# A change to a kernel

A Trainium2 kernel in raw Bass. Each change is traced through the code before it is run; then its result is given, and at the end why.

## The inputs

From the reference program:

~~~python
kernel_name = 'mk_gnn_preln_d4_gnn_r8_9b9afd'
~~~

The reference program's inputs, by name, type and shape:

~~~text
x: float32 [1250, 512]
src: int32 [20000]
dst: int32 [20000]
L0_gnn_W_l: float32 [512, 512]
L0_gnn_b_l: float32 [512]
L0_gnn_W_r: float32 [512, 512]
L0_gnn_gamma: float32 [512]
L0_gnn_beta: float32 [512]
L1_gnn_norm1_g: float32 [512]
L1_gnn_norm1_b: float32 [512]
L1_gnn_norm2_g: float32 [512]
L1_gnn_norm2_b: float32 [512]
L1_gnn_W_conv: float32 [512, 512]
L1_gnn_b_conv: float32 [512]
L1_gnn_Wq: float32 [512, 512]
L1_gnn_Wk: float32 [512, 512]
L1_gnn_Wv: float32 [512, 512]
L1_gnn_Wo: float32 [512, 512]
L1_gnn_proj: float32 [256, 64]
L2_gnn_Ws: float32 [8, 512, 64]
L2_gnn_Wb: float32 [8, 64]
L2_gnn_a_w: float32 [8, 128]
L2_gnn_a_b: float32 [8]
L3_gnn_W: float32 [512, 1536]
~~~

## The kernel

This version passes the check below. Parts that the changes do not touch are left out, as marked.

~~~python
from contextlib import ExitStack
import concourse.bass as bass
from concourse import mybir
ALU = mybir.AluOpType
ACT = mybir.ActivationFunctionType
AX = mybir.AxisListType.X
F32, BF16, F16 = mybir.dt.float32, mybir.dt.bfloat16, mybir.dt.float16
I32, I16 = mybir.dt.int32, mybir.dt.int16
RMAX = bass.bass_isa.ReduceOp.max
N, E, D = 1250, 20000, 512
TILES, ROWS = 10, 125
KD = D // 128
CHUNK = 125
PAIRS = E // (2 * CHUNK)
H, DH = 8, 64
VA = DH + 1
NPERF, MPERF = 256, 256
PB = NPERF // 128
# ... lines 19 to 25 stand in the diff
def wide_matmul(pe, ps, rows, lhsT, rhs, start, stop):
    for lo, hi in ((0, 512), (512, 1024), (1024, N)):
        mm = pe.matmul(ps[0:rows, lo:hi], lhsT, rhs[:, lo:hi], start=start, stop=stop)
    return mm
def block_at(ps, rows, t):
    at = 512 * (t // 4) + ROWS * (t % 4)
    return ps[0:rows, at:at + ROWS]
def blocks_out(copy, dst, ps, rows):
    banks = ps[0:rows, :].rearrange("p (b c) -> p b c", b=3)
    copy(dst[:, 0:1000].rearrange("p (b c) -> p b c", b=2), banks[:, 0:2, 0:500])
    return copy(dst[:, 1000:N], banks[:, 2, 0:250])
def gnn_program(nc, a, out, layers=4):
    ctx = ExitStack()
    with ctx:
        def sb(name, shape, dt=F32):
            return ctx.enter_context(nc.sbuf_tensor(name, shape, dt))
        def sem(name):
            return ctx.enter_context(nc.semaphore(name))
        x_nm = sb("x_nm", [128, TILES, D])
# ... lines 45 to 54 stand in the diff
        nbias = sb("nbias", [128, TILES])
        vec = sb("vec", [128, 8, KD])
        bl_c, ga0_c, be0_c, g1_c, b1_c, g2_c, b2_c, bc_c = [vec[:, i, :] for i in range(8)]
# ... lines 58 to 77 left out
        tcol = sb("tcol", [128, H, TILES])
        bcol = sb("bcol", [128, H, TILES])
        b08 = sb("b08", [128, H, TILES])
        b02 = sb("b02", [128, H, TILES])
        bst = sb("bst", [128, 2, TILES])
        mcol = sb("mcol", [128, 2, TILES])
        zcol = sb("zcol", [128, 2, TILES])
        ucol = sb("ucol", [128, 2, 2, TILES])
# ... lines 86 to 89 left out
        def region(off, shape, dt=F32):
            n = 1
            for s in shape:
                n *= s
            words = (n * SIZE[dt] + 3) // 4
            assert off + words <= AW, (off, words)
            v = arena[:, off:off + words]
            if dt != F32:
                v = v.bitcast(dt)
            if len(shape) == 2:
                v = v.rearrange("p (a b) -> p a b", a=shape[0])
            if len(shape) == 3:
                v = v.rearrange("p (a b c) -> p a b c", a=shape[0], b=shape[1])
            return v
# ... lines 104 to 143 left out
        w_row = [region(3750 + 2500 * i, [N]) for i in range(2)]
        prob = [region(7500 + 1250 * i, [N]) for i in range(2)]
        mask = region(10120, [TILES, N], BF16)
        v_aug = region(16370, [TILES, H, VA])
        score = [region(21570 + 1250 * i, [N]) for i in range(3)]
        wb_row = region(21570, [D])
        ab_row = region(22100, [H])
        ex2 = [region(25320 + 1250 * i, [N]) for i in range(2)]
        w_gat = region(27820, [KD, H, DH])
# ... lines 153 to 164 stand in the diff
        def acc_view(ps):
            return ps[0:ROWS, 0:1024].rearrange("p (u c) -> p u c", u=2)[:, :, 0:HEAD_HALF * VA].rearrange(
# ... lines 167 to 181 stand in the diff
            def __init__(self, eng, semaphore):
                self.eng, self.sem, self.base, self.n = eng, semaphore, 0, 0
            def __call__(self, ins):
                self.n += 1
                ins.then_inc(self.sem, 1)
                self.eng.wait_ge(self.sem, self.base + self.n)
        def phase_end(eng, n):
            eng.drain().then_inc(S["phase_done"], 1)
            eng.wait_ge(S["phase_done"], 5 * n)
        @block.sync
        def _(sp):
            col = "(k p) -> p k"
            sp.dma_start(e_raw[0:PAIRS, 0, :], a["dst"].rearrange("(p e) -> p e", p=PAIRS)).then_inc(S["edges_in"], 16)
            sp.dma_start(e_raw[0:PAIRS, 1, :], a["src"].rearrange("(p e) -> p e", p=PAIRS)).then_inc(S["edges_in"], 16)
            for t in range(0, TILES, 5):
                sp.dma_start(x_nm[0:ROWS, t:t + 5, :], a["x"].rearrange("(t p) f -> p t f", p=ROWS)[:, t:t + 5, :]).then_inc(S["x_in"], 16)
            with nc.allow_non_contiguous_dma(reason="feature vectors as columns, 4 bytes a partition"):
                for i, name in enumerate(["L0_gnn_b_l", "L0_gnn_gamma", "L0_gnn_beta", "L1_gnn_norm1_g",
                                          "L1_gnn_norm1_b", "L1_gnn_norm2_g", "L1_gnn_norm2_b", "L1_gnn_b_conv"]):
                    sp.dma_start(vec[:, i, :], a[name].rearrange(col, p=128)).then_inc(S["vec_in"], 16)
# ... lines 202 to 204 left out
            rows = "(k p) n -> p k n"
            phase_end(sp, 1)
            sp.dma_start(w_nat[0], a["L0_gnn_W_l"].rearrange(rows, p=128)).then_inc(S["w_in"], 16)
            sp.dma_start(w_nat[1], a["L0_gnn_W_r"].rearrange(rows, p=128)).then_inc(S["w_in"], 16)
            phase_end(sp, 2)
            sp.dma_start(w_a, a["L1_gnn_Wq"].rearrange(rows, p=128)).then_inc(S["w_in"], 16)
            sp.dma_start(w_b, a["L1_gnn_Wk"].rearrange(rows, p=128)).then_inc(S["w_in"], 16)
            sp.dma_start(wv, a["L1_gnn_Wv"].rearrange(rows, p=128)).then_inc(S["w_in"], 16)
            sp.dma_start(wo, a["L1_gnn_Wo"].rearrange(rows, p=128)).then_inc(S["w_in"], 16)
            phase_end(sp, 3)
            sp.dma_start(w_a, a["L1_gnn_W_conv"].rearrange(rows, p=128)).then_inc(S["w_in"], 16)
            phase_end(sp, 4)
            for k in range(KD):
                sp.dma_start(w_gat[:, k, :, :], a["L2_gnn_Ws"][:, 128 * k:128 * k + 128, :].rearrange("h p d -> p h d")).then_inc(S["w_in"], 16)
            sp.dma_start(wb_row, a["L2_gnn_Wb"].rearrange("h d -> (h d)").partition_broadcast(128)).then_inc(S["w_in"], 16)
            sp.dma_start(a_rows.rearrange("p h d -> p (h d)"), a["L2_gnn_a_w"].rearrange("h d -> (h d)").partition_broadcast(128)).then_inc(S["w_in"], 16)
            sp.dma_start(ab_row, a["L2_gnn_a_b"].partition_broadcast(128)).then_inc(S["w_in"], 16)
            phase_end(sp, 5)
            phase_end(sp, 6)
            w3 = a["L3_gnn_W"].rearrange(rows, p=128)
            sp.dma_start(w_k, w3[:, :, D:2 * D]).then_inc(S["w_in"], 16)
# ... lines 226 to 231 stand in the diff
        @block.gpsimd
# ... lines 233 to 245 stand in the diff
            done(pool.iota(down_row, pattern=[[-1, PAIRS]], base=PAIRS, **many))
            pool.iota(iota_h[:, :], pattern=[[1, N]], base=0, **many).then_inc(S["consts_set"], 1)
            for t in range(TILES):
                pool.wait_ge(S["counts_f32"], t + 1)
                pool.tensor_copy(cnt[0:ROWS, t, :], cnt_f[t % 2][0:ROWS, :]).then_inc(S["counts_i16"], 1)
            phase_end(pool, 1)
            def widen(base):
                for n in range(2 * TILES):
                    if n >= 2:
                        pool.wait_ge(S["cT_used"], base + n - 1)
                    pool.tensor_copy(cntT_f[n % 2][0:ROWS, :], cntT[0:ROWS, n % TILES, :]).then_inc(S["cT_f32"], 1)
            widen(0)
            pool.wait_ge(S["hT_made"], KD)
            pool.tensor_tensor(x_nm[0:ROWS, :, :], x_nm[0:ROWS, :, :], h_nm[0:ROWS, :, :], ALU.add).then_inc(S["x_plus_h"], 1)
# ... lines 260 to 266 left out
            for t in range(TILES):
# ... lines 268 to 270 left out
                for r in range(2):
                    m = pool.tensor_tensor(a_mul[0:ROWS, r, :, :], v_aug[0:ROWS, t, :, 0:DH],
                                           a_rows[0:ROWS, :, DH * r:DH * r + DH], ALU.mult)
                m.then_inc(S["wx_mul"], 1)
            phase_end(pool, 5)
# ... lines 276 to 284 stand in the diff
            def copy(dst, src, **k):
                return act.activation(dst, src, ACT.Copy, **k)
            for t in range(TILES + 1):
                if t < TILES:
                    act.wait_ge(S["tile_counted"], t + 1)
                    if t >= 2:
                        act.wait_ge(S["counts_i16"], t - 1)
                        act.wait_ge(S["counts_turning"], 3 * (t - 1))
                    copy(cnt_f[t % 2][0:ROWS, :], psW[t % 2][0:ROWS, 0:N], accum_out=deg_col[0:ROWS, t:t + 1]).then_inc(S["counts_f32"], 1)
                if t >= 1:
                    for r, (lo, hi) in enumerate(((0, 4), (4, 8), (8, 10))):
                        n = 3 * (t - 1) + r
                        act.wait_ge(S["counts_turning"], n + 1)
# ... lines 298 to 304 stand in the diff
                act.wait_ge(S["var_ready"], roots[0])
                act.activation(root[0:rows, 0:cols], var_eps[0:rows, 0:cols], ACT.Sqrt).then_inc(S["root_out"], 1)
            def relu_norm(l):
                take_root(ROWS, TILES)
                act.wait_ge(S["ln_ready"], l + 1)
                for t in range(TILES):
                    act.activation(h_nm[0:ROWS, t, :], x_nm[0:ROWS, t, :], ACT.Relu, bias=nbias[0:ROWS, t:t + 1],
                                   scale=rstd[0:ROWS, t:t + 1]).then_inc(S["h_made"], 1)
            phase_end(act, 1)
            relu_norm(0)
            for n in range(2 * KD):
                act.wait_ge(S["w_turned"], n + 1)
                w = (w_a, w_b)[n // KD]
                copy(w[:, n % KD, :], psS[n % 2][:, :]).then_inc(S["w_turn_read"], 1)
            for f in range(KD):
                act.wait_ge(S["y_full"], f + 1)
                act.activation(yT[:, f, :], psW[f % 2][:, 0:N], ACT.Identity, bias=bl_c[:, f:f + 1]).then_inc(S["y_out"], 1)
            take_root(128, KD)
            act.wait_ge(S["y_stats"], 1)
            for f in range(KD):
                act.activation(yT[:, f, :], yT[:, f, :], ACT.Relu, bias=shf[:, f:f + 1], scale=scl[:, f:f + 1]).then_inc(S["y_scaled"], 1)
            phase_end(act, 2)
            if layers >= 2:
                relu_norm(1)
                take_root(128, KD)
                for r in range(2):
                    act.wait_ge(S["qk_full"], r + 1)
                    act.mul(qkT[:, r, :], psW[r][:, 0:KD * NPERF], DH ** -0.25).then_inc(S["qk_out"], 1)
                act.wait_ge(S["proj_turned"], 1)
                copy(projT[:, :], psW[1][:, 1024:1024 + MPERF]).then_inc(S["proj_out"], 1)
# ... lines 335 to 347 left out
                for h in range(H):
                    act.wait_ge(S["qf_turned"], h + 1)
                    copy(qfT[:, h, :], psS[h % 2][:, :]).then_inc(S["qfT_out"], 1)
                act.wait_ge(S["at_turned"], 1)
                copy(attnT.rearrange("p k n -> p (k n)"), psW[0][:, 0:KD * NPERF]).then_inc(S["atT_out"], 1)
                act.wait_ge(S["o_full"], 1)
                copy(oT.rearrange("p k n -> p (k n)"), psW[1][:, 0:KD * NPERF]).then_inc(S["o_out"], 1)
                phase_end(act, 3)
                for f in range(KD):
                    act.wait_ge(S["conv_full"], f + 1)
                    act.activation(yT[:, f, :], psW[f % 2][:, 0:N], ACT.Relu, bias=bc_c[:, f:f + 1]).then_inc(S["conv_out"], 1)
                take_root(128, KD)
                act.wait_ge(S["y_stats"], 2)
                for f in range(KD):
                    act.activation(yT[:, f, :], yT[:, f, :], ACT.Identity, bias=shf[:, f:f + 1], scale=scl[:, f:f + 1]).then_inc(S["y_scaled"], 1)
            else:
                phase_end(act, 3)
            phase_end(act, 4)
            if layers >= 3:
                relu_norm(2)
# ... lines 368 to 378 stand in the diff
                def exps(h, b):
                    for t in range(TILES):
                        n = h * TILES + t
# ... lines 382 to 384 left out
                        else:
                            act.wait_ge(S["prob_made"], n - 1)
                        act.activation(ex2[t % 2][0:ROWS, :], score[t % 2][0:ROWS, :], ACT.Exp,
# ... lines 388 to 397 left out
            else:
                phase_end(act, 5)
            phase_end(act, 6)
# ... lines 401 to 432 stand in the diff
        @block.vector
# ... lines 434 to 439 stand in the diff
            dve.tensor_copy(e_f[0:PAIRS, :, :], e_raw[0:PAIRS, :, :]).then_inc(S["edges_f32"], 1)
            dve.wait_ge(S["edges_f32"], 1)
            dve.tensor_reduce(pair_mm[0:PAIRS, 0:1], e_f[0:PAIRS, 0, :], AX, ALU.max)
            dve.tensor_reduce(pair_mm[0:PAIRS, 1:2], e_f[0:PAIRS, 0, :], AX, ALU.min).then_inc(S["pair_bounds"], 1)
            dve.wait_ge(S["edges_turned"], 1)
            src = psS[0][0:ROWS, 0:4 * PAIRS].rearrange("e (s g p) -> e s p g", s=2, g=2)
            for s in range(2):
                c = dve.tensor_copy(e_col[0:ROWS, s, :, :], src[:, s, :, :])
# ... lines 448 to 455 left out
            lo, hi, tile_hi, n_pairs, incl, excl, rest = (bnd[:, i, :] for i in range(7))
# ... lines 457 to 477 left out
            for g in range(2):
                dve.sem_inc(S[f"hot{g}_free"], 1)
            for t in range(TILES):
                first, start, end = (dve.value_load(bounds_i[0:1, i * TILES + t:i * TILES + t + 1], min_val=m,
                                                    max_val=TILES * PAIRS - (1 - m) if i else PAIRS - 1)
                                     for i, m in ((0, 0), (1, 0), (2, 1)))
                with dve.Fori(start, end) as n:
                    k = nc.s_assert_within(n - start + first, 0, PAIRS - 1,
                                           skip_runtime_bounds_check_because="first + (end - start) <= PAIRS by construction")
                    for g in range(2):
                        dve.wait_ge(S[f"hot{g}_free"], n + 1)
                        ts(hot_src[g][0:ROWS, :], iota_h[0:ROWS, :], e_col[0:ROWS, 1, k, g:g + 1], None, ALU.is_equal)
                        ts(hot_dst[g][0:ROWS, 0:ROWS], iota_h[0:ROWS, t * ROWS:(t + 1) * ROWS],
                           e_col[0:ROWS, 0, k, g:g + 1], None, ALU.is_equal).then_inc(S[f"hot{g}_made"], 1)
            roots = [0]
            def rsqrt(dst, var):
                rows, cols = dst.shape
                ts(var_eps[0:rows, 0:cols], var, EPS, None, ALU.add).then_inc(S["var_ready"], 1)
                roots[0] += 1
                dve.wait_ge(S["root_out"], roots[0])
                done(dve.reciprocal(dst, root[0:rows, 0:cols]))
            def ln_stats(l):
# ... lines 500 to 508 left out
                stt(nbias[0:ROWS, :], mv[0:ROWS, :, 0], -1.0, rstd[0:ROWS, :], ALU.mult, ALU.mult).then_inc(S["ln_ready"], 1)
                for k in range(KD):
                    dve.wait_ge(S["h_turned"], KD * l + k + 1)
                    blocks_out(dve.tensor_copy, hT[:, k, :], psW[k % 2], 128).then_inc(S["hT_made"], 1)
# ... lines 513 to 525 left out
            def add_back(base):
                for t in range(TILES):
                    dve.wait_ge(S["z_turned"], base + t + 1)
                    tt(x_nm[0:ROWS, t, :], x_nm[0:ROWS, t, :], psS[t % 2][0:ROWS, :], ALU.add).then_inc(S["x_updated"], 1)
            def sums(h, b, layer, ps):
                dve.wait_ge(S["prob_used"], (layer * H + h + 1) * TILES)
                acc = acc_view(ps)
                rd = rden[0:ROWS, b, :]
                rd2 = rd.rearrange("p (u t) -> p u t", u=2)
                done(ts(rd2, acc[:, :, :, DH], TINY, None, ALU.max))
                done(dve.reciprocal(rd, rd))
# ... lines 537 to 542 stand in the diff
            dve.wait_ge(S["deg_rows"], 1)
            done(dve.reciprocal(rdeg_b, rdeg_b))
            done(ts(pos_b, pos_b, 1.0, None, ALU.min))
            phase_end(dve, 1)
            ln_stats(0)
            for k in range(KD):
                dve.wait_ge(S["cT_used"], TILES * (k // 2 + 1))
                tt(aggT[:, k, :], psW[k % 2][:, 0:N], rdeg_b, ALU.mult).then_inc(S["agg_read"], 1)
# ... lines 551 to 555 left out
            if layers >= 2:
# ... lines 557 to 564 left out
                tt(sq, qkT, qkT, ALU.mult).then_inc(S["sq_made"], 1)
# ... lines 566 to 575 left out
                stt(kbias[:, :, :], kdiag[:, :, :], -1.0, kmaxa[:, :].unsqueeze(2).to_broadcast([128, H, PB]),
                    ALU.mult, ALU.subtract).then_inc(S["kbias_set"], 1)
                for h in range(H):
                    dve.wait_ge(S["kf_exp"], h + 1)
                    ts(kf[:, h, :], kf[:, h, :], MPERF ** -0.5, KEPS, ALU.mult, ALU.add).then_inc(S["kf_made"], 1)
                for h in range(H):
                    dve.wait_ge(S["uq_full"], h + 1)
                    done(dve.tensor_reduce(qmax[:, h, :], psW[h % 2][:, 0:PB * MPERF].rearrange("p (b m) -> p b m", b=PB), AX, ALU.max))
                    stt(qbias[:, h, :], qdiag[:, h, :], -1.0, qmax[:, h, :], ALU.mult, ALU.subtract).then_inc(S["uq_max"], 1)
                for h in range(H):
                    dve.wait_ge(S["qf_exp"], h + 1)
                    ts(qf[:, h, :], qf[:, h, :], MPERF ** -0.5, KEPS, ALU.mult, ALU.add).then_inc(S["qf_made"], 1)
                for h in range(H):
                    dve.wait_ge(S["kv_full"], h + 1)
                    dve.tensor_copy(kv_perf[:, h, :, :], psW[h % 2][:, 0:PB * VA].rearrange("p (b d) -> p b d", b=PB)).then_inc(S["kv_out"], 1)
                for h in range(H):
# ... lines 592 to 595 left out
                    tt(attn[:, :, h * DH:(h + 1) * DH], at[:, :, 0:DH], pz[:, h, :].unsqueeze(2).to_broadcast([128, PB, DH]),
                       ALU.mult).then_inc(S["at_out"], 1)
                phase_end(dve, 3)
                for k in range(KD):
                    dve.wait_ge(S["cT_used"], 2 * TILES + TILES * (k // 2 + 1))
                    done(stt(aggT[:, k, :], psW[k % 2][:, 0:N], scl1[:, k:k + 1], rdeg_b, ALU.mult, ALU.mult))
                    stt(aggT[:, k, :], pos_b, shf1[:, k:k + 1], aggT[:, k, :], ALU.mult, ALU.add).then_inc(S["agg_read"], 1)
# ... lines 603 to 612 left out
            if layers >= 3:
                ln_stats(2)
                dve.wait_ge(S["w_in"], 16 * (7 + KD + 3))
                for t in range(TILES):
                    dve.wait_ge(S["wx_full"], t + 1)
                    tt(v_aug[0:ROWS, t, :, 0:DH], psS[t % 2][0:ROWS, :].rearrange("p (h d) -> p h d", h=H),
                       wb_row[0:ROWS, :].rearrange("p (h d) -> p h d", h=H), ALU.add).then_inc(S["wx_out"], 1)
                    dve.wait_ge(S["wx_mul"], t + 1)
                    dve.tensor_reduce(tcol[0:ROWS, :, t], a_mul[0:ROWS, 0, :, :], AX, ALU.add)
                    dve.tensor_reduce(bcol[0:ROWS, :, t], a_mul[0:ROWS, 1, :, :], AX, ALU.add).then_inc(S["ab_cols"], 1)
                dve.wait_ge(S["ab_cols"], TILES)
                tt(tcol[0:ROWS, :, :], tcol[0:ROWS, :, :], ab_row[0:ROWS, :].unsqueeze(2).to_broadcast([ROWS, H, TILES]), ALU.add)
                ts(b08[0:ROWS, :, :], bcol[0:ROWS, :, :], 0.8, None, ALU.mult)
# ... lines 626 to 634 stand in the diff
                        r = dve.tensor_tensor_reduce(junk[0:ROWS, t % 5, :], b_row[b][0:ROWS, :], mask[0:ROWS, t, :], 1.0, 2 * NEG,
                                                     ALU.add, ALU.max, mcol[0:ROWS, b, t:t + 1])
                        if t % 5 == 4:
                            done(r)
                            take_wait()
# ... lines 640 to 646 stand in the diff
                        n = h * TILES + t
                        if t < TILES:
                            stt(score[t % 2][0:ROWS, :], u_row[b][0:ROWS, :], b08[0:ROWS, h, t:t + 1], w_row[b][0:ROWS, :],
                                ALU.add, ALU.max).then_inc(S["score_made"], 1)
                        if t >= 1:
                            m = n - 1
                            dve.wait_ge(S["ex_made"], m + 1)
                            if not (isinstance(h, int) and h == 0 and t < 3):
                                dve.wait_ge(S["prob_used"], m - 1)
                            stt(prob[(t - 1) % 2][0:ROWS, :], ex2[(t - 1) % 2][0:ROWS, :], CAP, cntT[0:ROWS, t - 1, :],
                                ALU.min, ALU.mult).then_inc(S["prob_made"], 1)
# ... lines 658 to 661 left out
                per, first = 2 * (PREP_STEPS + SUM_STEPS), done.n
                with dve.Fori(0, H // 2 - 1) as g:
# ... lines 664 to 669 left out
                    sums(2 * g + 2, 0, 0, psW[1])
                assert done.n - first == per
                done.base, done.n = 0, first + per * (H // 2 - 1)
                tiles(H - 1, 1)
                sums(H - 1, 1, 0, psW[1])
            else:
                phase_end(dve, 5)
# ... lines 677 to 704 stand in the diff
        @block.tensor
# ... lines 706 to 711 stand in the diff
                for g in range(2):
                    at = (2 * s + g) * PAIRS
                    m = turn(psS[0][0:CHUNK, at:at + PAIRS], e_f[0:PAIRS, s, g * CHUNK:(g + 1) * CHUNK], PAIRS)
            m.then_inc(S["edges_turned"], 1)
            pe.wait_ge(S["pair_bounds"], 1)
            for r in range(2):
                m = turn(psS[1][0:1, r * PAIRS:(r + 1) * PAIRS], pair_mm[0:PAIRS, r:r + 1], PAIRS)
            m.then_inc(S["bounds_turned"], 1)
            pe.wait_ge(S["bounds_set"], 1)
            def turn_counts(t):
                pe.wait_ge(S["counts_f32"], t + 1)
                for r, (lo, hi) in enumerate(((0, 4), (4, 8), (8, 10))):
                    n = 3 * t + r
                    if n >= 2:
                        pe.wait_ge(S["counts_turn_read"], n - 1)
# ... lines 727 to 730 left out
                    m.then_inc(S["counts_turning"], 1)
            def zero_matmul(ps, start, stop):
                for lo, hi in ((0, 512), (512, 1024), (1024, N)):
                    mm = pe.matmul(ps[0:ROWS, lo:hi], zero_bf[:, 0:ROWS], zero_bf[:, 0:hi - lo], start=start, stop=stop)
                return mm
            for t in range(TILES):
                start, end = (pe.value_load(bounds_i[0:1, i * TILES + t:i * TILES + t + 1], min_val=i - 1,
                                            max_val=TILES * PAIRS) for i in (1, 2))
                if t >= 2:
                    pe.wait_ge(S["counts_f32"], t - 1)
# ... lines 741 to 743 left out
                with pe.Fori(start, end) as n:
                    for g in range(2):
                        pe.wait_ge(S[f"hot{g}_made"], n + 1)
                        wide_matmul(pe, psW[t % 2], ROWS, hot_dst[g][0:ROWS, 0:ROWS], hot_src[g][0:ROWS, :], False, False).then_inc(S[f"hot{g}_free"], 1)
                zero_matmul(psW[t % 2], False, True).then_inc(S["tile_counted"], 1)
                if t >= 1:
# ... lines 750 to 756 stand in the diff
                    m = pe.matmul(block_at(ps, 128, t), sel[:, t, :], row, start=True, stop=True)
                m.then_inc(signal, 1)
            spread(psW[0], row_sb[:, 0, :], S["deg_wide"])
# ... lines 760 to 769 left out
            def aggregate(base):
                for half in range(2):
                    if half == 1:
                        pe.wait_ge(S["agg_read"], (base // TILES // 2) * KD + 2)
                    for j in range(TILES):
                        n = half * TILES + j
                        pe.wait_ge(S["cT_f32"], base + n + 1)
# ... lines 777 to 781 left out
            def turn_back(base):
                for t in range(TILES):
                    if t >= 2:
                        pe.wait_ge(S["x_updated"], base + t - 1)
# ... lines 786 to 912 left out
            if layers >= 3:
# ... lines 914 to 916 left out
                for t in range(TILES):
                    if t >= 2:
                        pe.wait_ge(S["wx_out"], t - 1)
                    for k in range(KD):
                        m = pe.matmul(psS[t % 2][0:ROWS, :], hT[:, k, t * ROWS:(t + 1) * ROWS],
                                      w_gat[:, k, :, :].rearrange("p h d -> p (h d)"), start=(k == 0), stop=(k == KD - 1))
                    m.then_inc(S["wx_full"], 1)
                phase_end(pe, 5)
                def rows_wide(h, b):
# ... lines 926 to 937 stand in the diff
                    for r in range(2):
# ... lines 939 to 945 stand in the diff
                    acc = acc_view(ps)
                    for i in range(TILES):
                        m = pe.matmul(acc[:, i // HEAD_HALF, i % HEAD_HALF, :], prob[t % 2][0:ROWS, i * ROWS:(i + 1) * ROWS],
                                      v_aug[0:ROWS, t, h, :], start=(t == 0 and i % HEAD_HALF == 0), stop=(t == TILES - 1),
                                      skip_group_check=True)
# ... lines 951 to 957 stand in the diff
                with pe.Fori(0, H // 2 - 1) as g:
                    rows_wide(2 * g + 2, 0)
                    gat_sums(2 * g + 1)
# ... lines 961 to 966 left out
            if layers >= 4:
# ... lines 968 to 970 left out
                for n in range(2 * KD):
                    if n >= 2:
                        pe.wait_ge(S["proj3_out"], n - 1)
                    w = (w_k, w_q)[n // KD]
                    for k in range(KD):
                        m = wide_matmul(pe, psW[n % 2], 128, w[:, k, 128 * (n % KD):128 * (n % KD) + 128], hT[:, k, :], k == 0, k == KD - 1)
                    m.then_inc(S["proj3_full"], 1)
                for t in range(TILES):
                    if t >= 2:
                        pe.wait_ge(S["v3_out"], t - 1)
                    for k in range(KD):
# ... lines 982 to 1011 stand in the diff
INS = ["x", "src", "dst", "L0_gnn_W_l", "L0_gnn_b_l", "L0_gnn_W_r", "L0_gnn_gamma", "L0_gnn_beta", "L1_gnn_norm1_g",
       "L1_gnn_norm1_b", "L1_gnn_norm2_g", "L1_gnn_norm2_b", "L1_gnn_W_conv", "L1_gnn_b_conv", "L1_gnn_Wq", "L1_gnn_Wk",
       "L1_gnn_Wv", "L1_gnn_Wo", "L1_gnn_proj", "L2_gnn_Ws", "L2_gnn_Wb", "L2_gnn_a_w", "L2_gnn_a_b", "L3_gnn_W"]
# ... lines 1015 to 1028 left out
~~~

## The check

Each version is built for the chip and then run in the instruction-level simulator with its race detector on. The run must end, and the outputs must be finite and agree with the reference within bounds. A version can fail by a data race, a semaphore race, a deadlock, NaN or inf, wrong values, a read of memory that it has not written, or a refusal by the build. The simulator fills memory that was never written with NaN and refuses most reads of bytes that still belong to an earlier tile.

## Change 1, to the kernel above

~~~diff
--- before.py
+++ after.py
@@ -19,7 +19,7 @@
 EPS, KEPS = 1e-5, 1e-6
 NEG = -1e30
 CAP = 1e30
-S3 = 11
+USES = (TILES + 1, TILES)
 TINY = 1e-30
 HEAD_HALF = 5
 SIZE = {F32: 4, I32: 4, BF16: 2, F16: 2, I16: 2}
@@ -45,10 +45,13 @@
         cnt = sb("cnt", [128, TILES, N], I16)
         cntT = sb("cntT", [128, TILES, N], I16)
         ident = sb("ident", [128, 128])
-        sel = sb("sel", [TILES, TILES, 128])
+        ident_bf = sb("ident_bf", [128, 128], BF16)
+        sel = sb("sel", [3 * TILES, TILES, 128], BF16)
+        parts = sb("parts", [128, 2, 2, 3, TILES], BF16)
+        split_rest = sb("split_rest", [128, 2, TILES])
         zero_bf = sb("zero_bf", [1, 512], BF16)
         deg_col = sb("deg_col", [128, TILES])
-        row_sb = sb("row_sb", [TILES, 2, ROWS])
+        row_sb = sb("row_sb", [3 * TILES, 2, ROWS], BF16)
         bn6 = sb("bn6", [128, TILES, 6])
         mv = sb("mv", [128, TILES, 2])
         rstd = sb("rstd", [128, TILES])
@@ -153,12 +156,13 @@
         a_mul = region(29868, [2, H, DH])
         junk = region(27820, [TILES // 2, N], BF16)
         a_rows = region(25320, [H, 2 * DH])
-        q_slot = [region(1250 * i, [N]) for i in range(2)]
-        k_slot = [region(2500 + 1250 * i, [N]) for i in range(2)]
-        ex3 = [region(5000 + 1250 * i, [N]) for i in range(2)]
+        k_part = [region(o, [KD, N], BF16) for o in (0, 2500, 21570)]
+        q_part = [region(o, [KD, N], BF16) for o in (24070, 26570, 29070)]
+        q12, q13, k11, k22, k31 = [[region(5120 + 3125 * b + 625 * i, [N], BF16) for b in range(2)] for i in range(5)]
+        ex3 = [region(11370 + 1250 * i, [N]) for i in range(2)]
+        prob3 = [region(13870 + 1250 * i, [N]) for i in range(2)]
+        mask3 = cntT[:, :, :].bitcast(BF16)
         w_k, w_q, w_v = [region(10120 + 2048 * i, [KD, D]) for i in range(3)]
-        q_all = region(21570, [KD, N])
-        k_all = region(26570, [KD, N])
         psW = [ctx.enter_context(nc.psum_tensor(f"wide{i}", [128, 1536], F32)) for i in range(2)]
         small = ctx.enter_context(nc.psum_tensor("small", [128, 1024], F32))
         psS = [small[:, 0:512], small[:, 512:1024]]
@@ -167,15 +171,15 @@
                 "p u (t d) -> p u t d", d=VA)
         names = """x_in edges_in vec_in w_in edges_f32 edges_turned edge_cols pair_bounds bounds_turned bounds_row
             pair_cols bounds_set consts_set hot0_made hot1_made hot0_free hot1_free tile_counted counts_f32
-            counts_i16 counts_turning counts_turn_read deg_turned deg_row_out deg_wide deg_rows
+            counts_i16 counts_turning counts_turn_read deg_split deg_turned deg_row_out deg_wide deg_rows
             ln_ready h_made h_turned hT_made x_plus_h cT_f32 cT_used agg_read w_turned w_turn_read y_full y_out
             y_stats y_scaled z_turned x_updated bn1_ready qk_full qk_out v_full v_out proj_turned proj_out sq_made
             diag_full diag_out uk_full uk_max kmax_all kbias_set uk2_full kf_exp kf_made uq_full uq_max qf_exp
             qf_made qf_turned qfT_out kv_full kv_out at_full at_out at_turned atT_out o_full o_out conv_full
             conv_out sum_made wx_full wx_out wx_mul ab_cols mask_made b_picked b_turned b_rows b_wide b_out
             uw_cols uw_turned uw_rows uw_wide uw_out score_made ex_made prob_made prob_used acc_read
-            proj3_full proj3_out v3_full v3_out slots_set s0_full s1_full s0_free s1_free
-            waits_taken var_ready root_out m_rows ones_set dve_done stored phase_done pool_done""".split()
+            proj3_full proj3_1 proj3_rest proj3_2 proj3_out v3_full v3_out slots_set s0_full s1_full s0_free s1_free
+            waits_taken var_ready root_out m_split dve_done stored phase_done pool_done""".split()
         S = {n: sem(n) for n in names}
         block = ctx.enter_context(nc.Block())
         class Order:
@@ -226,6 +230,19 @@
             sp.dma_start(w_q, w3[:, :, 0:D]).then_inc(S["w_in"], 16)
             sp.dma_start(w_v, w3[:, :, 2 * D:3 * D]).then_inc(S["w_in"], 16)
             phase_end(sp, 7)
+            def stack(b, g):
+                own = slice(DH * b, DH * b + DH)
+                for dst, (top, low) in ((q12, (q_part[0], q_part[1])), (k11, (k_part[0], k_part[0])), (k22, (k_part[1], k_part[1])),
+                                        (q13, (q_part[0], q_part[2])), (k31, (k_part[2], k_part[0]))):
+                    sp.dma_start(dst[b][0:DH, :], top[own, g, :]).then_inc(S["slots_set"], 16)
+                    sp.dma_start(dst[b][DH:128, :], low[own, g, :]).then_inc(S["slots_set"], 16)
+            if layers >= 4:
+                stack(0, 0)
+                stack(1, 0)
+                with sp.Fori(0, H // 2 - 1) as g:
+                    for b in range(2):
+                        sp.wait_ge(S["acc_read"], H + 2 * g + b + 1)
+                        stack(b, g + 1)
             phase_end(sp, 8)
             sp.dma_start(out.rearrange("(t p) f -> p t f", p=ROWS), x_nm[0:ROWS, :, :]).then_inc(S["stored"], 16)
             sp.wait_ge(S["stored"], 16)
@@ -233,13 +250,15 @@
         def _(pool):
             done = Order(pool, S["pool_done"])
             pool.memset(ident[:, :], 1.0)
-            pool.memset(sel[:, :, :], 1.0)
+            pool.memset(sel[:, :, :], 0.0)
             pool.memset(half_c[:, :], 0.5)
             done(pool.memset(zero_bf[:, :], 0.0))
             done(pool.affine_select(out=ident[:, :], in_=ident[:, :], compare_op=ALU.is_equal, fill=0.0, base=0,
                                     pattern=[[-1, 128]], channel_multiplier=1))
-            done(pool.affine_select(out=sel[:, :, :], in_=sel[:, :, :], compare_op=ALU.is_equal, fill=0.0, base=0,
-                                    pattern=[[-1, TILES], [0, 128]], channel_multiplier=1))
+            for r in range(3):
+                done(pool.affine_select(out=sel[:, :, :], in_=sel[:, :, :], compare_op=ALU.not_equal, fill=1.0, base=-r * TILES,
+                                        pattern=[[-1, TILES], [0, 128]], channel_multiplier=1))
+            pool.tensor_copy(ident_bf[:, :], ident[:, :])
             many = dict(allow_small_or_imprecise_dtypes=True, channel_multiplier=0)
             done(pool.iota(tile_lo, pattern=[[ROWS, TILES]], base=0, **many))
             done(pool.iota(up_row, pattern=[[1, PAIRS]], base=1, **many))
@@ -276,9 +295,6 @@
             phase_end(pool, 6)
             pool.memset(v_aug[0:ROWS, :, :, DH], 1.0)
             phase_end(pool, 7)
-            for b in range(2):
-                o = pool.memset(k_slot[b][DH:VA, :], 1.0)
-            o.then_inc(S["ones_set"], 1)
             phase_end(pool, 8)
         @block.scalar
         def _(act):
@@ -298,7 +314,7 @@
                         src = psS[n % 2][0:ROWS, 0:(hi - lo) * ROWS].rearrange("p (b c) -> p b c", b=hi - lo)
                         copy(cntT[0:ROWS, lo:hi, (t - 1) * ROWS:t * ROWS], src).then_inc(S["counts_turn_read"], 1)
             act.wait_ge(S["deg_turned"], 1)
-            copy(row_sb[:, 0, :], psS[1][0:TILES, 0:ROWS]).then_inc(S["deg_row_out"], 1)
+            copy(row_sb[:, 0, :], psS[1][0:3 * TILES, 0:ROWS]).then_inc(S["deg_row_out"], 1)
             roots = [0]
             def take_root(rows, cols):
                 roots[0] += 1
@@ -368,11 +384,11 @@
                 phase_end(act, 5)
                 def rows_out(h, b):
                     act.wait_ge(S["b_turned"], h + 1)
-                    copy(row_sb[:, 0, :], psS[1][0:TILES, 0:ROWS]).then_inc(S["b_rows"], 1)
+                    copy(row_sb[:, 0, :], psS[1][0:3 * TILES, 0:ROWS]).then_inc(S["b_rows"], 1)
                     act.wait_ge(S["b_wide"], h + 1)
                     blocks_out(copy, b_row[b][0:ROWS, :], psW[0], ROWS).then_inc(S["b_out"], 1)
                     act.wait_ge(S["uw_turned"], h + 1)
-                    copy(row_sb[:, :, :].rearrange("p r c -> p (r c)"), psS[1][0:TILES, 0:2 * ROWS]).then_inc(S["uw_rows"], 1)
+                    copy(row_sb[:, :, :].rearrange("p r c -> p (r c)"), psS[1][0:3 * TILES, 0:2 * ROWS]).then_inc(S["uw_rows"], 1)
                     for r, dst in enumerate((u_row[b], w_row[b])):
                         act.wait_ge(S["uw_wide"], 2 * h + r + 1)
                         blocks_out(copy, dst[0:ROWS, :], psW[0], ROWS).then_inc(S["uw_out"], 1)
@@ -401,32 +417,22 @@
             if layers >= 4:
                 relu_norm(3)
                 for n in range(2 * KD):
+                    part, scale = ((k_part, 1.0), (q_part, DH ** -0.5))[n // KD]
                     act.wait_ge(S["proj3_full"], n + 1)
-                    dst, s = ((k_all, 1.0), (q_all, DH ** -0.5))[n // KD]
-                    act.mul(dst[:, n % KD, :], psW[n % 2][:, 0:N], s).then_inc(S["proj3_out"], 1)
+                    act.mul(part[0][:, n % KD, :], psW[n % 2][:, 0:N], scale).then_inc(S["proj3_1"], 1)
+                    act.wait_ge(S["proj3_rest"], n + 1)
+                    copy(part[1][:, n % KD, :], psW[n % 2][:, 0:N]).then_inc(S["proj3_2"], 1)
                 phase_end(act, 7)
-                def slots(h, b, g):
-                    act.wait_ge(S["prob_used"], (H + h - 1) * TILES)
-                    copy(q_slot[b][0:DH, :], q_all[DH * b:DH * b + DH, g, :])
-                    copy(k_slot[b][0:DH, :], k_all[DH * b:DH * b + DH, g, :]).then_inc(S["slots_set"], 1)
-                def head(h, b):
-                    act.wait_ge(S["s1_full"], S3 * h + 6)
-                    copy(row_sb[:, 0, :], psW[1][0:TILES, 0:ROWS]).then_inc(S["s1_free"], 1)
-                    act.wait_ge(S["s0_full"], S3 * h + 6)
-                    blocks_out(lambda d, s: act.mul(d, s, -1.0), q_slot[b][DH:VA, :], psW[0][DH:VA, :], 1).then_inc(S["s0_free"], 1)
+                def head(h):
+                    act.wait_ge(S["s0_full"], USES[0] * h + TILES // 2 + 1)
+                    copy(row_sb[:, 0, :], psW[0][0:3 * TILES, 0:ROWS]).then_inc(S["s0_free"], 1)
                     for t in range(TILES):
-                        act.wait_ge(S[f"s{t % 2}_full"], S3 * h + 7 + t // 2)
+                        i = t % 2
+                        act.wait_ge(S[f"s{i}_full"], USES[i] * (h + 1) - TILES // 2 + t // 2 + 1)
                         act.wait_ge(S["prob_made"], H * TILES + h * TILES + t - 1)
-                        act.activation(ex3[t % 2][0:ROWS, :], psW[t % 2][0:ROWS, 0:N], ACT.Exp).then_inc(S[f"s{t % 2}_free"], 1)
-                slots(0, 0, 0)
-                slots(1, 1, 0)
-                head(0, 0)
-                with act.Fori(0, H // 2 - 1) as g:
-                    slots(2 * g + 2, 0, g + 1)
-                    head(2 * g + 1, 1)
-                    slots(2 * g + 3, 1, g + 1)
-                    head(2 * g + 2, 0)
-                head(H - 1, 1)
+                        act.activation(ex3[i][0:ROWS, :], psW[i][0:ROWS, 0:N], ACT.Exp).then_inc(S[f"s{i}_free"], 1)
+                with act.Fori(0, H) as h:
+                    head(h)
             else:
                 phase_end(act, 7)
             phase_end(act, 8)
@@ -434,6 +440,7 @@
         def _(dve):
             done = Order(dve, S["dve_done"])
             tt, ts, stt = dve.tensor_tensor, dve.tensor_scalar, dve.scalar_tensor_tensor
+            SPLIT_STEPS = 3
             def take_wait():
                 dve.sem_inc(S["waits_taken"], 1)
             dve.wait_ge(S["edges_in"], 32)
@@ -537,6 +544,14 @@
                 done(tt(head_sum[0:ROWS, :, :, :], acc[:, :, :, 0:DH], rd2.unsqueeze(3).to_broadcast([ROWS, 2, HEAD_HALF, DH]), ALU.mult))
                 xs = x_nm[0:ROWS, :, :].rearrange("p t (h d) -> p t h d", h=H)[:, :, h, :]
                 tt(xs, xs, head_sum[0:ROWS, :, :, :].rearrange("p u t d -> p (u t) d"), ALU.add).then_inc(S["acc_read"], 1)
+            def split_cols(dst, src, scale):
+                rest = split_rest[0:ROWS, :, :]
+                done(ts(dst[:, 0, :], src, scale, None, ALU.mult))
+                done(stt(rest[:, 0, :], src, scale, dst[:, 0, :], ALU.mult, ALU.subtract))
+                done(dve.tensor_copy(dst[:, 1, :], rest[:, 0, :]))
+                return tt(dst[:, 2, :], rest[:, 0, :], dst[:, 1, :], ALU.subtract)
+            dve.wait_ge(S["counts_f32"], TILES)
+            split_cols(parts[0:ROWS, 0, 0, :, :], deg_col[0:ROWS, :], 1.0).then_inc(S["deg_split"], 1)
             dve.wait_ge(S["deg_wide"], 1)
             done(blocks_out(dve.tensor_copy, pos_b, psW[0], 128))
             ts(rdeg_b, pos_b, 1.0, None, ALU.max).then_inc(S["deg_rows"], 1)
@@ -626,9 +641,9 @@
                 ts(b02[0:ROWS, :, :], bcol[0:ROWS, :, :], 0.2, None, ALU.mult)
                 done(ts(mask[0:ROWS, :, :], cnt[0:ROWS, :, :], 0.0, NEG, ALU.is_equal, ALU.mult))
                 phase_end(dve, 5)
-                PREP_STEPS, SUM_STEPS = 4, 3
+                PREP_STEPS, SUM_STEPS = 15, 3
                 def prep(h, b):
-                    dve.tensor_copy(bst[0:ROWS, b, :], bcol[0:ROWS, h, :]).then_inc(S["b_picked"], 1)
+                    split_cols(parts[0:ROWS, b, 0, :, :], bcol[0:ROWS, h, :], 1.0).then_inc(S["b_picked"], 1)
                     dve.wait_ge(S["b_out"], h + 1)
                     take_wait()
                     for t in range(TILES):
@@ -640,7 +655,9 @@
                     done(tt(zcol[0:ROWS, b, :], mcol[0:ROWS, b, :], tcol[0:ROWS, h, :], ALU.add))
                     done(stt(mcol[0:ROWS, b, :], zcol[0:ROWS, b, :], 0.2, zcol[0:ROWS, b, :], ALU.mult, ALU.max))
                     tt(ucol[0:ROWS, b, 0, :], tcol[0:ROWS, h, :], mcol[0:ROWS, b, :], ALU.subtract)
-                    stt(ucol[0:ROWS, b, 1, :], tcol[0:ROWS, h, :], 0.2, mcol[0:ROWS, b, :], ALU.mult, ALU.subtract).then_inc(S["uw_cols"], 1)
+                    done(stt(ucol[0:ROWS, b, 1, :], tcol[0:ROWS, h, :], 0.2, mcol[0:ROWS, b, :], ALU.mult, ALU.subtract))
+                    done(split_cols(parts[0:ROWS, b, 0, :, :], ucol[0:ROWS, b, 0, :], 1.0))
+                    split_cols(parts[0:ROWS, b, 1, :, :], ucol[0:ROWS, b, 1, :], 1.0).then_inc(S["uw_cols"], 1)
                 def tiles(h, b):
                     dve.wait_ge(S["uw_out"], 2 * h + 2)
                     for t in range(TILES + 1):
@@ -677,28 +694,47 @@
             phase_end(dve, 6)
             if layers >= 4:
                 ln_stats(3)
+                for n in range(2 * KD):
+                    part, scale = ((k_part, 1.0), (q_part, DH ** -0.5))[n // KD]
+                    ps = psW[n % 2][:, 0:N]
+                    dve.wait_ge(S["proj3_1"], n + 1)
+                    stt(ps, ps, scale, part[0][:, n % KD, :], ALU.mult, ALU.subtract).then_inc(S["proj3_rest"], 1)
+                    dve.wait_ge(S["proj3_2"], n + 1)
+                    tt(part[2][:, n % KD, :], ps, part[1][:, n % KD, :], ALU.subtract).then_inc(S["proj3_out"], 1)
                 for t in range(TILES):
                     dve.wait_ge(S["v3_full"], t + 1)
                     dve.tensor_copy(v_aug[0:ROWS, t, :, 0:DH], psS[t % 2][0:ROWS, :].rearrange("p (h d) -> p h d", h=H)).then_inc(S["v3_out"], 1)
-                done(ts(mask[0:ROWS, :, :], cntT[0:ROWS, :, :], 0.0, NEG, ALU.is_equal, ALU.mult))
+                done(ts(mask3[0:ROWS, :, :], cntT[0:ROWS, :, :], 0.0, NEG, ALU.is_equal, ALU.mult))
                 phase_end(dve, 7)
-                def head3(h, b):
+                def maximum(h, t):
+                    i = t % 2
+                    dve.wait_ge(S[f"s{i}_full"], USES[i] * h + t // 2 + 1)
+                    take_wait()
+                    return dve.tensor_tensor_reduce(psW[i][0:ROWS, 0:N], psW[i][0:ROWS, 0:N], mask3[0:ROWS, t, :], 1.0, 2 * NEG,
+                                                    ALU.add, ALU.max, mcol[0:ROWS, 0, t:t + 1]).then_inc(S[f"s{i}_free"], 1)
+                def maxima(h, last):
                     for t in range(TILES):
-                        dve.wait_ge(S[f"s{t % 2}_full"], S3 * h + t // 2 + 1)
-                        take_wait()
-                        dve.tensor_tensor_reduce(psW[t % 2][0:ROWS, 0:N], psW[t % 2][0:ROWS, 0:N], mask[0:ROWS, t, :], 1.0, 2 * NEG,
-                                                 ALU.add, ALU.max, mcol[0:ROWS, b, t:t + 1]).then_inc(S[f"s{t % 2}_free"], 1)
+                        maximum(h, t)
+                        if last is not None and t == 6:
+                            sums(last, 0, 1, small)
+                    done(dve.drain())
+                    split_cols(parts[0:ROWS, 0, 0, :, :], mcol[0:ROWS, 0, :], -1.0).then_inc(S["m_split"], 1)
+                def probs(h):
                     for t in range(TILES):
-                        n = (H + h) * TILES + t
-                        dve.wait_ge(S[f"s{t % 2}_free"], S3 * h + 8 + t // 2)
+                        n, i = (H + h) * TILES + t, t % 2
+                        dve.wait_ge(S[f"s{i}_free"], USES[i] * (h + 1) - TILES // 2 + t // 2 + 2)
                         dve.wait_ge(S["prob_used"], n - 1)
-                        stt(prob[t % 2][0:ROWS, :], ex3[t % 2][0:ROWS, :], CAP, cnt[0:ROWS, t, :], ALU.min, ALU.mult).then_inc(S["prob_made"], 1)
-                    sums(h, b, 1, small)
-                with dve.Fori(0, H // 2) as g:
-                    done.base = g * (2 * SUM_STEPS)
-                    head3(2 * g, 0)
-                    head3(2 * g + 1, 1)
-                done.base = 0
+                        stt(prob3[i][0:ROWS, :], ex3[i][0:ROWS, :], CAP, cnt[0:ROWS, t, :], ALU.min, ALU.mult).then_inc(S["prob_made"], 1)
+                maxima(0, None)
+                per, first = SPLIT_STEPS + 1 + SUM_STEPS, done.n
+                with dve.Fori(0, H - 1) as h:
+                    done.base = h * per
+                    probs(h)
+                    maxima(h + 1, h)
+                assert done.n - first == per
+                done.base, done.n = 0, first + per * (H - 1)
+                probs(H - 1)
+                sums(H - 1, 0, 1, small)
             else:
                 phase_end(dve, 7)
             phase_end(dve, 8)
@@ -706,6 +742,8 @@
         def _(pe):
             def turn(dst, src, k):
                 return pe.transpose(dst, src, ident[0:k, 0:k])
+            def turn_parts(ps, src):
+                return pe.matmul(ps[0:3 * TILES, 0:ROWS], src.rearrange("p r t -> p (r t)"), ident_bf[0:ROWS, 0:ROWS], start=True, stop=True)
             pe.wait_ge(S["consts_set"], 1)
             pe.wait_ge(S["edges_f32"], 1)
             for s in range(2):
@@ -750,7 +788,8 @@
                     turn_counts(t - 1)
             turn_counts(TILES - 1)
             pe.wait_ge(S["counts_turn_read"], 3 * TILES)
-            turn(psS[1][0:TILES, 0:ROWS], deg_col[0:ROWS, :], ROWS).then_inc(S["deg_turned"], 1)
+            pe.wait_ge(S["deg_split"], 1)
+            turn_parts(psS[1], parts[0:ROWS, 0, 0, :, :]).then_inc(S["deg_turned"], 1)
             pe.wait_ge(S["deg_row_out"], 1)
             def spread(ps, row, signal):
                 for t in range(TILES):
@@ -926,12 +965,12 @@
                     pe.wait_ge(S["b_picked"], h + 1)
                     if not (isinstance(h, int) and h == 0):
                         pe.wait_ge(S["uw_out"], 2 * h)
-                    turn(psS[1][0:TILES, 0:ROWS], bst[0:ROWS, b, :], ROWS).then_inc(S["b_turned"], 1)
+                    turn_parts(psS[1], parts[0:ROWS, b, 0, :, :]).then_inc(S["b_turned"], 1)
                     pe.wait_ge(S["b_rows"], h + 1)
                     spread(psW[0], row_sb[:, 0, :], S["b_wide"])
                     pe.wait_ge(S["uw_cols"], h + 1)
                     for r in range(2):
-                        m = turn(psS[1][0:TILES, r * ROWS:(r + 1) * ROWS], ucol[0:ROWS, b, r, :], ROWS)
+                        m = turn_parts(psS[1][:, r * ROWS:(r + 1) * ROWS], parts[0:ROWS, b, r, :, :])
                     m.then_inc(S["uw_turned"], 1)
                     pe.wait_ge(S["uw_rows"], h + 1)
                     pe.wait_ge(S["b_out"], h + 1)
@@ -939,7 +978,7 @@
                         if r == 1:
                             pe.wait_ge(S["uw_out"], 2 * h + 1)
                         spread(psW[0], row_sb[:, r, :], S["uw_wide"])
-                def weigh(h, layer, t, ps):
+                def weigh(h, layer, t, ps, prob):
                     pe.wait_ge(S["prob_made"], (layer * H + h) * TILES + t + 1)
                     if t == 0:
                         pe.wait_ge(S["acc_read"], layer * H + h)
@@ -951,7 +990,7 @@
                     m.then_inc(S["prob_used"], 1)
                 def gat_sums(h):
                     for t in range(TILES):
-                        weigh(h, 0, t, psW[1])
+                        weigh(h, 0, t, psW[1], prob)
                 rows_wide(0, 0)
                 rows_wide(1, 1)
                 gat_sums(0)
@@ -982,30 +1021,49 @@
                         m = pe.matmul(psS[t % 2][0:ROWS, :], hT[:, k, t * ROWS:(t + 1) * ROWS], w_v[:, k, :], start=(k == 0), stop=(k == KD - 1))
                     m.then_inc(S["v3_full"], 1)
                 phase_end(pe, 7)
-                pe.wait_ge(S["ones_set"], 1)
                 for i in range(2):
                     pe.sem_inc(S[f"s{i}_free"], 1)
-                def head(h, b):
-                    pe.wait_ge(S["slots_set"], h + 1)
+                def scores_for_max(h, b, last):
+                    pe.wait_ge(S["slots_set"], 160 * (h + 1))
                     for t in range(TILES):
-                        pe.wait_ge(S[f"s{t % 2}_free"], S3 * h + t // 2 + 1)
-                        wide_matmul(pe, psW[t % 2], ROWS, q_slot[b][0:DH, t * ROWS:(t + 1) * ROWS], k_slot[b][0:DH, :],
-                                    True, True).then_inc(S[f"s{t % 2}_full"], 1)
-                    pe.wait_ge(S["s0_free"], S3 * h + 6)
-                    pe.wait_ge(S["s1_free"], S3 * h + 6)
-                    turn(psW[1][0:TILES, 0:ROWS], mcol[0:ROWS, b, :], ROWS).then_inc(S["s1_full"], 1)
-                    pe.wait_ge(S["s1_free"], S3 * h + 7)
-                    spread(psW[0], row_sb[:, 0, :], S["s0_full"])
-                    for t in range(TILES + 1):
-                        if t < TILES:
-                            pe.wait_ge(S[f"s{t % 2}_free"], S3 * h + 7 + t // 2)
-                            wide_matmul(pe, psW[t % 2], ROWS, k_slot[b][0:VA, t * ROWS:(t + 1) * ROWS], q_slot[b][0:VA, :],
-                                        True, True).then_inc(S[f"s{t % 2}_full"], 1)
-                        if t >= 1:
-                            weigh(h, 1, t - 1, small)
-                with pe.Fori(0, H // 2) as g:
-                    head(2 * g, 0)
-                    head(2 * g + 1, 1)
+                        i = t % 2
+                        pe.wait_ge(S[f"s{i}_free"], USES[i] * h + t // 2 + 1)
+                        own = slice(t * ROWS, (t + 1) * ROWS)
+                        wide_matmul(pe, psW[i], ROWS, q12[b][:, own], k11[b], True, False)
+                        wide_matmul(pe, psW[i], ROWS, q12[b][:, own], k22[b], False, True).then_inc(S[f"s{i}_full"], 1)
+                        if last is not None and t in (2, 4):
+                            weigh(last, 1, TILES - 2 + (t - 2) // 2, small, prob3)
+                def scores(h, b):
+                    pe.wait_ge(S["m_split"], h + 1)
+                    pe.wait_ge(S["s0_free"], USES[0] * h + TILES // 2 + 1)
+                    turn_parts(psW[0], parts[0:ROWS, 0, 0, :, :]).then_inc(S["s0_full"], 1)
+                    for t in range(TILES):
+                        i = t % 2
+                        pe.wait_ge(S[f"s{i}_free"], USES[i] * (h + 1) - TILES // 2 + t // 2 + 1)
+                        own = slice(t * ROWS, (t + 1) * ROWS)
+                        wide_matmul(pe, psW[i], ROWS, k11[b][:, own], q12[b], True, False)
+                        wide_matmul(pe, psW[i], ROWS, k22[b][:, own], q12[b], False, False)
+                        wide_matmul(pe, psW[i], ROWS, k31[b][:, own], q13[b], False, False)
+                        for lo, hi in pieces:
+                            j = lo // ROWS
+                            m = pe.matmul(psW[i][0:ROWS, lo:hi], sel[:, j, 0:ROWS], row_sb[:, 0, lo - j * ROWS:hi - j * ROWS],
+                                          start=False, stop=hi in (512, 1024, N), skip_group_check=True)
+                        m.then_inc(S[f"s{i}_full"], 1)
+                        if t >= 2:
+                            weigh(h, 1, t - 2, small, prob3)
+                cuts = sorted({512, 1024, *range(0, N + 1, ROWS)})
+                pieces = list(zip(cuts, cuts[1:]))
+                scores_for_max(0, 0, None)
+                with pe.Fori(0, H // 2 - 1) as g:
+                    scores(2 * g, 0)
+                    scores_for_max(2 * g + 1, 1, 2 * g)
+                    scores(2 * g + 1, 1)
+                    scores_for_max(2 * g + 2, 0, 2 * g + 1)
+                scores(H - 2, 0)
+                scores_for_max(H - 1, 1, H - 2)
+                scores(H - 1, 1)
+                for t in (TILES - 2, TILES - 1):
+                    weigh(H - 1, 1, t, small, prob3)
             else:
                 phase_end(pe, 7)
             phase_end(pe, 8)
~~~

### Trace

1. Hunks in order.
- Constants: `S3` goes, `USES = (11, 10)` arrives.
- SBUF: `ident_bf`, `parts`, `split_rest` are new; `sel` and `row_sb` become 30-partition bf16.
- Arena: `k_part`, `q_part`, the five stacked pairs, `ex3`, `prob3`, and `mask3` over `cntT`.
- Semaphores: `deg_split`, `proj3_1`, `proj3_rest`, `proj3_2`, `m_split` added; `m_rows`, `ones_set` removed.
- SP: `stack` DMAs on `slots_set`.
- Pool: three selects for `sel`, a copy to `ident_bf`; the ones memset is removed.
- ACT: 30-row copies, two-stage projection output, one `head(h)` loop.
- DVE: `split_cols`, new prep steps, projection remainder, `maxima`/`probs`.
- PE: `turn_parts`, split scores, delayed `weigh`.

2. Space. `sel` shrinks from 5120 to 2560 B and `row_sb` from 1000 to 500 B. `ident_bf` adds 256 B, `parts` 240 B, `split_rest` 80 B. The total falls. In the arena, a `[4,1250]` bf16 part takes 2500 words: `k_part` at 0..2500, 2500..5000, 21570..24070; `q_part` at 24070..31570, the old end of `k_all`. Stacks run 5120..11370, `ex3` ..13870, `prob3` ..16370, where `v_aug` starts. No two phase-8 buffers overlap. The places of `hT` and `h_nm` are left out. The first write to `k_part[0]` follows `proj3_full` 1, which follows every hT block and so the turning of every h tile. Any overlap with `h_nm` is therefore ordered, while one with `hT` cannot be judged from the print.

3. `sel`: the expression is `p - t - 10r`. `not_equal` keeps the 0 and fills 1 where p = t + 10r. For t=4 the ones are at p = 4, 14, 24. `turn_parts` gives rows (r t) by multiplying `[125,30]` with `ident_bf[0:125,0:125]`, so part r of tile t lands at row 10r + t. The spread sums the three parts. `ident_bf` is written after a waited select and before `consts_set`.

4. Does `split_cols` have stale reads? First result `done`, rest `done`, second part `done`, then the third part. Every same-engine read follows a wait. Before the degree split, `dve.wait_ge(S["counts_f32"], TILES)` covers `deg_col`. PE waits `deg_split`.

5. Prep steps: 3 (first split) + 2 (t=4, 9) + 2 (zcol, mcol) + 1 (ucol) + 4 (waited split) + 3 = 15, as written. Overwriting `parts[b,0]` follows `b_out` h+1, hence the turn of it. The next prep for that b follows `tiles`, which waits `uw_out` 2h+2.

6. Projection: for n=0 ACT writes part 0 and signals `proj3_1`; DVE rewrites PSUM in place with one PSUM input and one SBUF input and signals `proj3_rest`; ACT copies part 1; DVE writes part 2 and signals `proj3_out`. PE at n=2 waits `proj3_out` 1. For n=7 the values are 8, 8, 8, 8. ACT and DVE never touch one bank at once here.

7. `mask3` overwrites `cntT` element for element, 2 bytes onto 2 bytes. After it, `probs` reads `cnt`, and no printed later line reads `cntT` as counts.

8. Bank counters. psW[0] has 5 max tiles, 1 turn, 5 score tiles: 11; psW[1] has 10. For h=0, free starts at 1; after maxima, `s0_free`=6. The turn waits 6; the ACT row copy waits `s0_full` 6 and makes 7. Score t=0 waits 11-5+1=7; t=1 waits 10-5+1=6. Exp t=0 waits `s0_full` 7, gives free 8, and `probs(0)` waits 8. At t=8 it waits 12, which is also what `scores_for_max(1)` waits at t=0. For h=7, the row copy waits 83, the last exp on psW[0] waits full 88, and free becomes 89. All agree.

9. Can the delayed `weigh` lock? At t=2 of `scores(0)`, PE waits `s0_free` 8 from exp 0, then weighs tile 0. Prob t=2 waits `prob_used` n-1 = 81, met by that weigh. Tiles 8 and 9 are weighed at t=2 and 4 of the next maximum pass. DVE issues maxima up to t=6 and only then `sums(0)`, so PE has what it needs at t=2 and t=4. `sums` waits 90, met. `weigh(1)` at t=0 waits `acc_read` 9, met by that sum. The last head weighs both after its scores. No cycle.

10. `done` counts: drain 1 + split 3 + sums 3 = 7 = `per`. After seven trips `n = first + 49`. Right.

11. Score pieces: cuts 500, 512, 625 give j=4 with columns 0..12 and 12..125; 1000, 1024, 1125 give j=8 with 0..24 and 24..125. They add -m where bits were set by `wide_matmul(..., True, False)`. Products are k1q1+k1q2, k2q1+k2q2, k3q1+k1q3: near fp32. How the group check treats pieces that close a group of another extent is not shown.

12. `slots_set`. Each `stack` issues ten DMAs of 16: 160. SP issues `stack(0, 0)` and `stack(1, 0)` with nothing between them, so twenty DMAs, 320 in all, are in flight on one semaphore. PE's first wait is `pe.wait_ge(S["slots_set"], 160 * (h + 1))` with h=0, that is 160. Which increments can meet it? The Trainium skill's page DMA: Bandwidth & Descriptors states that completion is not FIFO per issuing engine, and that a wait on a semaphore shared by DMAs in flight can be filled by a later DMA's early completions. Increments of slot 0 and early ones of slot 1, from engines that run ahead, can give 160 together while, say, part of `k11[0][DH:128]` has not landed. PE then reads it in `wide_matmul(pe, psW[i], ROWS, q12[b][:, own], k11[b], True, False)`.

13. Does another line close it? `phase_end(sp, 7)` comes before the DMAs and `phase_end(sp, 8)` after. No other wait on `slots_set` precedes PE's.

14. Does the loop repeat it? `stack(0, 1)` waits `acc_read` 9, which needs `weigh(0, 9)`, which stands after PE's wait for 320. `stack(1, 1)` waits 10, which needs the wait for 480 passed. From there one stack is in flight at a time. Slot reuse is ordered too, since sums of h follow the score matmuls of h. Only the opening pair is exposed.

15. Weighing. The counters, splits and PSUM traffic close. The opening pair of stacks leaves a wait that different increments can meet, on every run's program order, with a possible read of unlanded bytes behind it. A semaphore race report is the forecast. The remaining doubts are the group check of step 11 and the hidden `hT` place.

Verdict before the run: it fails with a semaphore race (chance of passing: 17 in 100).

### Result

The version failed with a semaphore race.

~~~text
SemaphoreRace: PE (I-6141) waits for semaphore $204 slots_set >= 160, which can be met by SP (I-97) (incremented it to 16), SP (I-98) (incremented it to 32), SP (I-99) (incremented it to 48), SP (I-100) (incremented it to 64), SP (I-101) (incremented it to 80), SP (I-102) (incremented it to 96), SP (I-103) (incremented it to 112), SP (I-104) (incremented it to 128), SP (I-105) (incremented it to 144), SP (I-106) (incremented it to 160) and also by SP (I-101) (incremented it to 80), SP (I-102) (incremented it to 96), SP (I-103) (incremented it to 112), SP (I-104) (incremented it to 128), SP (I-105) (incremented it to 144), SP (I-106) (incremented it to 160), SP (I-107) (incremented it to 176), SP (I-108) (incremented it to 192), SP (I-109) (incremented it to 208), SP (I-110) (incremented it to 224): on hardware the wait may pass after either.
~~~

## Trying a fix

Step 12 found it: I-97 to I-106 are the ten DMAs of `stack(0, 0)`, I-107 to I-110 the first four of `stack(1, 0)`, all on `slots_set`, which PE awaits at 160. A repair must hold the second stack until the first has landed.

~~~diff
--- before.py
+++ after.py
@@ -239,4 +239,5 @@
             if layers >= 4:
                 stack(0, 0)
+                sp.wait_ge(S["slots_set"], 160)
                 stack(1, 0)
                 with sp.Fori(0, H // 2 - 1) as g:
~~~

SP now issues `stack(1, 0)` only after all 160 increments of `stack(0, 0)`, so its increments are ordered after those that PE's first wait counts. The later stacks follow `acc_read` 9, 10 and so on, each behind PE's preceding wait. No count, space or lock changes, since nothing else feeds the new wait. The remaining risk is a fault the race hid: the group check on the split pieces, the left-out place of `hT`, or the value bounds. Chance of passing: 77 in 100.

The patched version stopped with an error in the simulator.

~~~text
RuntimeError: Attempt to read from psum tensor wide0 but that data is in the middle of an accumulation group. 
~~~

### A second try, on top of the first

The race of the first try is gone. The fault it hid, which step 11 left open, now shows. `wide0` is `psW[0]`. In `scores`, `wide_matmul(..., True, False)` opens groups over 0..512, 512..1024 and 1024..1250, and two more wide products keep them open. The closing falls to the row pieces, whose `stop=hi in (512, 1024, N)` is true only for 500..512, 1000..1024 and 1125..1250, but these pieces carry `skip_group_check=True`. The likely reader is the Exp of `head`, on `psW[i][0:ROWS, 0:N]`; the message names no line. `psW[1]` has the same slip through the same loop. A repair can close each group over the extent that opened it. Issuing the pieces third, without stop, and the `k31` product last does so, whatever the skipped check records.

~~~diff
--- before.py
+++ after.py
@@ -1045,10 +1045,10 @@
                         wide_matmul(pe, psW[i], ROWS, k11[b][:, own], q12[b], True, False)
                         wide_matmul(pe, psW[i], ROWS, k22[b][:, own], q12[b], False, False)
-                        wide_matmul(pe, psW[i], ROWS, k31[b][:, own], q13[b], False, False)
+                        assert pieces[-1][1] == N
                         for lo, hi in pieces:
                             j = lo // ROWS
-                            m = pe.matmul(psW[i][0:ROWS, lo:hi], sel[:, j, 0:ROWS], row_sb[:, 0, lo - j * ROWS:hi - j * ROWS],
-                                          start=False, stop=hi in (512, 1024, N), skip_group_check=True)
-                        m.then_inc(S[f"s{i}_full"], 1)
+                            pe.matmul(psW[i][0:ROWS, lo:hi], sel[:, j, 0:ROWS], row_sb[:, 0, lo - j * ROWS:hi - j * ROWS],
+                                      start=False, stop=False, skip_group_check=True)
+                        wide_matmul(pe, psW[i], ROWS, k31[b][:, own], q13[b], False, True).then_inc(S[f"s{i}_full"], 1)
                         if t >= 2:
                             weigh(h, 1, t - 2, small, prob3)
~~~

Every group now opens and closes with the same three extents, as in `scores_for_max`, and the pieces only add between. The sum has the same terms in another order, and `s0_full` and `s1_full` still rise once per tile, on the last matmul in program order. Row data is ready, since `s0_free` 7 precedes tile 0. A fault further on, in the exponentials, the weighing or the value bounds, could still be hidden, as the run stopped before them. Chance of passing: 80 in 100.

The patched version passed the check.

The run confirms both patches together; the first alone did not pass, the second alone was not run, and no chip ran them. The SP wait cures the race with more order than needed: the two opening stacks no longer overlap, though their slots are disjoint. The first try says that a repair must hold the second stack; that is too strong, since a semaphore for each slot would also remove the race. The reordering closes the groups by the simulator's rule; all three-part products and row pieces stay. The added `assert pieces[-1][1] == N` orders nothing. The printed code shows no other place to mend.

## Why change 1 failed

The deciding rule for the race is on the skill page DMA: Bandwidth & Descriptors: completion is not FIFO per issuing engine, and DMAs in flight on one semaphore can fill each other's count. Before the change ACT set `slots_set` once per slot, after copies that it ran in order, so a lower count could not come from a later slot.

A chip could be harmed by the race: PE could multiply stale bytes. Not run.

The second fault rests on the simulator's rule, borne out by the two runs: PSUM that the simulator counts as in the middle of an accumulation group may not be read. The skill page PSUM — Partial Sum Buffer gives `last_mm` no observable effect on the hardware, so by that page the missing stops alone would not change a chip's sums, and the second patch only satisfies the simulator's check. That patch both widens the stop and moves it to matmuls without `skip_group_check=True`, so the runs do not tell the effects of the two apart.

The trace in hindsight. The forecast was right, and by the real cause of this failure. Step 12 decided it, with steps 13 and 14 showing that nothing else closes the opening pair and that later stacks are held apart.

Step 11 left the group check open. The first try's run showed a fault there: with the closing stops left to the old pieces, a read of `wide0` is refused once the race is gone. In the patched version the pieces come before the `k31` product, which closes the groups, and the check passes.

Step 2 left `hT`'s place open because its lines are left out. The passing run reported no fault there.

To carry over. When DMA batches for two slots are issued with no wait between them on one semaphore, a threshold for the first batch alone can be met by the second. An increment that the wait does not count is safe when it is ordered after the wait or after the increments that the wait counts. Count each slot on its own semaphore, or wait for the first batch before issuing the second. For the simulator, check too that an accumulation group has been stopped before its columns are read.
